# A change to a kernel

A Trainium2 kernel in raw Bass. Each change is traced through the code before it is run; then its result is given, and at the end why.

## The inputs

From the reference program:

~~~python
kernel_name = 'mk_macaron_d1_jaxref_r8_457fb9'
_drawn_inputs = setup_inputs
def setup_inputs(seed: int=0):
    np.random.seed(seed)
    _w = jnp.asarray
    def _L0_attn_setup():
        import jax, jax.numpy as jnp
        import numpy as np
        D_MODEL = 128
        NUM_HEADS = 16
        HEAD_DIM = D_MODEL // NUM_HEADS
        LN_EPS = 1e-05
        def _layernorm(x, gamma, beta):
            mu = jnp.mean(x, axis=-1, keepdims=True)
            var = jnp.mean(jnp.square(x - mu), axis=-1, keepdims=True)
            return (x - mu) * jax.lax.rsqrt(var + LN_EPS) * gamma + beta
        key = jax.random.key(seed)
        ks = jax.random.split(key, 7)
        B, S, D = (2, 256, D_MODEL)
        x = jax.random.normal(ks[0], (B, S, D), dtype=jnp.float32)
        lim1 = 1.0 / np.sqrt(D)
        W1 = jax.random.uniform(ks[1], (D, 4 * D), minval=-lim1, maxval=lim1, dtype=jnp.float32)
        b1 = jax.random.uniform(ks[2], (4 * D,), minval=-lim1, maxval=lim1, dtype=jnp.float32)
        W2 = jax.random.uniform(ks[3], (D, D), minval=-lim1, maxval=lim1, dtype=jnp.float32)
        b2 = jax.random.uniform(ks[4], (D,), minval=-lim1, maxval=lim1, dtype=jnp.float32)
        gamma = jnp.ones((D,), dtype=jnp.float32)
        beta = jnp.zeros((D,), dtype=jnp.float32)
        return {'x': x, 'W1': W1, 'b1': b1, 'W2': W2, 'b2': b2, 'gamma': gamma, 'beta': beta}
    _L0_attn_in = _L0_attn_setup()
    def _L0_ffn_setup():
        import jax, jax.numpy as jnp
        import numpy as np
        D_MODEL = 128
        D_FF = 512
        NUM_EXPERTS = 8
        TOP_K = 2
        B, S = (4, 512)
        key = jax.random.key(seed)
        ks = jax.random.split(key, 7)
        s_dm = 1.0 / np.sqrt(D_MODEL)
        s_ff = 1.0 / np.sqrt(D_FF)
        return {'x': jax.random.normal(ks[0], (B, S, D_MODEL), jnp.float32), 'router_w': jax.random.normal(ks[1], (D_MODEL, NUM_EXPERTS), jnp.float32) * s_dm, 'router_b': jnp.zeros((NUM_EXPERTS,), jnp.float32), 'w1': jax.random.normal(ks[2], (NUM_EXPERTS, D_MODEL, D_FF), jnp.float32) * s_dm, 'b1': jnp.zeros((NUM_EXPERTS, D_FF), jnp.float32), 'w2': jax.random.normal(ks[3], (NUM_EXPERTS, D_FF, D_MODEL), jnp.float32) * s_ff, 'b2': jnp.zeros((NUM_EXPERTS, D_MODEL), jnp.float32)}
    _L0_ffn_in = _L0_ffn_setup()
    _d = {'L0_attn_x': _L0_attn_in['x'], 'L0_attn_W1': _L0_attn_in['W1'], 'L0_attn_b1': _L0_attn_in['b1'], 'L0_attn_W2': _L0_attn_in['W2'], 'L0_attn_b2': _L0_attn_in['b2'], 'L0_attn_gamma': _L0_attn_in['gamma'], 'L0_attn_beta': _L0_attn_in['beta'], 'L0_ffn_router_w': _L0_ffn_in['router_w'], 'L0_ffn_router_b': _L0_ffn_in['router_b'], 'L0_ffn_w1': _L0_ffn_in['w1'], 'L0_ffn_b1': _L0_ffn_in['b1'], 'L0_ffn_w2': _L0_ffn_in['w2'], 'L0_ffn_b2': _L0_ffn_in['b2']}
    _x0 = _d['L0_attn_x']
    _d['L0_attn_x'] = jax.random.normal(jax.random.fold_in(jax.random.key(seed), 1), (8, 256, 128), dtype=_x0.dtype)
    del _x0
    return _d
def setup_inputs(seed=0):
    import zlib
    import numpy as np
    out = dict(_drawn_inputs(seed))
    spreads = {'L0_attn_gamma': (1.0, 0.2),
     'L0_attn_beta': (0.0, 0.1),
     'L0_ffn_router_b': (0.0, 0.1),
     'L0_ffn_b1': (0.0, 0.1),
     'L0_ffn_b2': (0.0, 0.1)}
    factors = {}
    for name, (base, spread) in spreads.items():
        noise = np.random.default_rng([zlib.crc32(name.encode()), seed]).standard_normal(out[name].shape)
        drawn = base * np.exp(spread * noise) if base else spread * noise
        out[name] = jnp.asarray(drawn.astype(out[name].dtype))
    for name, factor in factors.items():
        out[name] = (out[name] * factor).astype(out[name].dtype)
    return out
~~~

## The kernel

This version passes the check below. Parts that the changes do not touch are left out, as marked.

~~~python
from contextlib import ExitStack
import numpy as np
import concourse.bass as bass
from concourse import mybir
F32 = mybir.dt.float32
F32R = mybir.dt.float32r
F16 = mybir.dt.float16
BF16 = mybir.dt.bfloat16
I32 = mybir.dt.int32
U32 = mybir.dt.uint32
ALU = mybir.AluOpType
ACT = mybir.ActivationFunctionType
AX = mybir.AxisListType
P = 128
D = 128
BATCH, SEQ = 8, 256
TOKENS = BATCH * SEQ
TILES = TOKENS // P
TPB = SEQ // P
HEADS, HD = 16, 8
HG = 4
GROUPS = HEADS // HG
REP = 4
EXPERTS, FF = 8, 512
CHUNKS = FF // P
TOPK = 2
SLOT_TILES = 40
MAP_STEP = 8
RING = 4
AHEAD = 5
EPS = 1e-5
RSQRT_SEED = 0x5F3759DF
NEWTON = 3
C_W1, C_W2, C_B1, C_B2 = 0, FF, 2 * FF, 2 * FF + CHUNKS
RECORD = C_B2 + D
class Steps:
    def __init__(self, engine, semaphore):
        self.engine, self.semaphore, self.count, self.turn = engine, semaphore, 0, 0
    def mark(self, instruction):
        instruction.then_inc(self.semaphore, 1)
        self.count += 1
    def settle(self):
        self.engine.wait_ge(self.semaphore, self.turn + self.count)
    def done(self, instruction):
        self.mark(instruction)
        self.settle()
    def enter(self, i, per_turn):
        self.turn, self.start, self.per_turn = i * per_turn, self.count, per_turn
    def leave(self, turns):
        assert self.count - self.start == self.per_turn, (self.count - self.start, self.per_turn)
        self.count, self.turn = self.start + turns * self.per_turn, 0
def wait(engine, semaphore, value):
    if not isinstance(value, int) or value > 0:
        engine.wait_ge(semaphore, value)
def macaron(nc, x, W1, b1, W2, b2, gamma, beta, router_w, router_b, w1, fb1, w2, fb2, out):
    ctx = ExitStack()
    with ctx:
        def sb(name, shape, dt=F32):
            return ctx.enter_context(nc.sbuf_tensor(name, shape, dt))
        def sem(name):
            return ctx.enter_context(nc.semaphore(name))
        xn_rows = nc.dram_tensor("xn_rows", [TOKENS, D], F32).ap()
        y_rows = nc.dram_tensor("y_rows", [TOPK * TOKENS + SLOT_TILES * P, D], F32).ap()
        ident = sb("ident", [P, P])
        ones = sb("ones", [P, P])
        ones_h = sb("ones_h", [P, P], BF16)
        before = sb("before", [P, P], BF16)
# ... lines 68 to 87 left out
        spread = sb("spread", [P, 4, GROUPS, P], F32R)
        X = sb("X", [P, TILES, D])
# ... lines 90 to 94 left out
        LG = sb("LG", [P, TILES, EXPERTS])
# ... lines 96 to 116 left out
        YL = region[:].rearrange("p (t j d) -> p t j d", j=TOPK, d=D)
        A = region[:].rearrange("p (n j q) -> p n j q", j=HG, q=SEQ)
# ... lines 119 to 128 left out
        XG = sb("XG", [P, RING, D])
        XT = sb("XT", [P, RING, P])
        WB = sb("WB", [P, RING, RECORD])
        HT = sb("HT", [P, 2, CHUNKS, P])
        YG = sb("YG", [P, RING, D])
        XTr = HT[:].rearrange("p a c q -> p a (c q)")
        XA = sb("XA", [P, TPB, D])
        xt_hi = sb("xt_hi", [P, SEQ], F32R)
        xt_lo = sb("xt_lo", [P, SEQ], F32R)
        QK = sb("QK", [P, 2, SEQ])
        qk_hi = sb("qk_hi", [P, 2, SEQ], F32R)
        qk_lo = sb("qk_lo", [P, 2, SEQ], F32R)
        uv_pre = sb("uv_pre", [P, TPB, 2 * D])
        U = sb("U", [P, TILES, D])
        XN = U
        VP = sb("VP", [P, 2, TPB, D + 32])
        KS = sb("KS", [P, 2, GROUPS, SEQ], F32R)
        QS = sb("QS", [P, GROUPS, SEQ])
        QM = sb("QM", [P, 2, GROUPS, HG, SEQ], F32R)
        AT = sb("AT", [P, GROUPS, SEQ])
        Z = sb("Z", [P, TPB, D])
        YT = sb("YT", [P, TPB, P])
        zst = sb("zst", [P, TPB, 6])
        z_sum = sb("z_sum", [P, TPB])
        z_diff = sb("z_diff", [P, TPB])
        z_var = sb("z_var", [P, TPB])
# ... lines 155 to 157 left out
        Y = sb("Y", [P, TPB, D])
        PS = ctx.enter_context(nc.psum_tensor("PS", [P, 8, 512], F32))
        names = """made passed loaded router_in  bias_ps bias_out set_up spread_zero dve_own
            ln_x xn_ready x_t_ps x_t_out logits_ps tops_diff exp_top chosen_made counts_ps
            load_made map_ps src_staged xg_t_ps xt_ready w_staged up_ps gelu_out down_ps y_ready y_loaded
            dst_staged x_out x_final ln_ready xn_attn xa_ready x_biased xt_ps xt_split qk_ps qk_act uv_ps uv_biased uv_act qk_split rep_ps rep_out qm_ready
            s_ps s_act av_ps at_out z_ps z_gated z_centred yt_ps yt_out y_ps y_out stored stored_xn""".split()
        S = {n: sem(n) for n in names}
# ... lines 166 to 172 left out
        LOADS = 9
        MADE = 16
# ... lines 175 to 177 left out
        OWN_PER_PAIR = 2 * 17
        QTR = TILES // 4
# ... lines 180 to 199 left out
            def ffn(f):
                for c in range(4):
                    sp.wait_ge(S["xn_ready"], 4 * f + c + 1)
                    sp.dma_start(xn_rows[c * QTR * P:(c + 1) * QTR * P, :].rearrange("(t p) d -> p t d", p=P),
                                 XN[:, c * QTR:(c + 1) * QTR, :]).then_inc(S["stored_xn"], 16)
                for k in range(RING):
                    sp.wait_ge(scattered[k], 16 * (f + 1) * SLOT_TILES // RING)
                for c in range(4):
                    rows = y_rows[c * QTR * P * TOPK:(c + 1) * QTR * P * TOPK, :]
                    sp.dma_start(YL[:, c * QTR:(c + 1) * QTR, :, :],
                                 rows.rearrange("(t p j) d -> p t j d", p=P, j=TOPK)).then_inc(y_back[c], 16)
# ... lines 211 to 217 left out
        def _(pool):
            def make(ins):
                ins.then_inc(made, 1)
            make(pool.memset(ident[:], 0.0))
# ... lines 222 to 225 left out
            make(pool.memset(ones8[:], 1.0))
            make(pool.iota(iota[:], pattern=[[1, P]], base=0, channel_multiplier=0,
                           allow_small_or_imprecise_dtypes=True))
            make(pool.iota(token_id[:], pattern=[[P, TILES]], base=0, channel_multiplier=1,
                           allow_small_or_imprecise_dtypes=True))
            make(pool.iota(rank_of[:], pattern=[[-1, EXPERTS]], base=EXPERTS, channel_multiplier=0,
                           allow_small_or_imprecise_dtypes=True))
            make(pool.iota(spare_row[:], pattern=[[P, SLOT_TILES]], base=TOPK * TOKENS + 1, channel_multiplier=1,
                           allow_small_or_imprecise_dtypes=True))
            make(pool.memset(running[:, 0:1], 0.0))
            pool.wait_ge(made, 11)
            make(pool.affine_select(out=ident[:], in_=ident[:], compare_op=ALU.not_equal, fill=1.0, base=0,
                                    pattern=[[-1, P]], channel_multiplier=1))
            make(pool.affine_select(out=before[:], in_=before[:], compare_op=ALU.is_gt, fill=0.0, base=0,
                                    pattern=[[1, P]], channel_multiplier=-1))
            make(pool.memset(VP[:, :, :, D:D + 32], 0.0))
            make(pool.affine_select(out=quarter[:], in_=quarter[:], compare_op=ALU.is_ge, fill=0.0, base=0,
                                    pattern=[[-32, HG]], channel_multiplier=1))
            pool.wait_ge(made, MADE - 1)
            make(pool.affine_select(out=quarter[:], in_=quarter[:], compare_op=ALU.is_ge, fill=0.0, base=31,
                                    pattern=[[32, HG]], channel_multiplier=-1))
            pool.memset(spread[:].bitcast(F32), 0.0).then_inc(spread_zero, 1)
            pool.wait_ge(loaded, 16 * LOADS)
            pool.tensor_copy(beta_all[:], cols[:, 1:2].to_broadcast([P, P])).then_inc(set_up, 1)
            pool.tensor_scalar(w_out_g[:], w_out[:], cols[:, 0:1], 1.0, ALU.mult, ALU.mult).then_inc(set_up, 1)
            pool.tensor_copy(w_in_hi[:], w_in[:]).then_inc(set_up, 1)
            pool.wait_ge(set_up, 3)
            pool.tensor_tensor(w_in_lo[:], w_in[:], w_in_hi[:].bitcast(F32), ALU.subtract).then_inc(set_up, 1)
            pool.wait_ge(spread_zero, 1)
            pool.wait_ge(made, MADE)
            picks = ident[:].rearrange("p (h d) -> p h d", d=HD)
            for part, copies in enumerate(((0, 1), (2, 3), (0, 2), (1, 3))):
                to = spread[:, part, :, :].rearrange("p g (j r d) -> p (g j) r d", r=REP, d=HD)
                for r in copies:
                    last = pool.tensor_copy(to[:, :, r, :], picks)
            last.then_inc(set_up, 1)
            def ffn(f):
                n0, r0 = f * SLOT_TILES, f * (SLOT_TILES // RING)
                def gather(s, k):
                    pool.wait_ge(S["src_staged"], s + (n0 + 1))
                    pool.sem_inc(S["passed"], 1)
                    pool.indirect_dma_start(XG[:, k, :], None, xn_rows,
                                            bass.IndirectOffsetOnAxis(ap=src_s[k][:], axis=0)).then_inc(gathered[k], 16)
                def scatter(s, k):
                    pool.wait_ge(S["y_ready"], s + (n0 + 1))
                    pool.sem_inc(S["passed"], 1)
                    pool.indirect_dma_start(y_rows, bass.IndirectOffsetOnAxis(ap=dst_s[k][:], axis=0),
                                            YG[:, k, :], None).then_inc(scattered[k], 16)
                def group(g, is_last=False, before_last=False):
                    for k in range(RING):
                        if not is_last and not (before_last and k + AHEAD >= 2 * RING):
                            gather(g * RING + k + AHEAD, (k + AHEAD) % RING)
                        scatter(g * RING + k, k)
                pool.wait_ge(S["stored_xn"], 64 * (f + 1))
                for s in range(AHEAD):
                    gather(s, s % RING)
                group(0)
                with pool.Fori(1, SLOT_TILES // RING - 2) as g:
                    group(g)
                group(SLOT_TILES // RING - 2, before_last=True)
                group(SLOT_TILES // RING - 1, is_last=True)
            def masks(b, par):
                for r in range(2):
                    pool.wait_ge(S["rep_out"], b * 4 + (r + 1))
                    if r == 0:
                        wait(pool, S["s_ps"], (b - 1) * 8)
                    pool.sem_inc(S["passed"], 1)
                    for j in range(HG):
                        last = pool.tensor_scalar(QM[:, par, 2 * r:2 * r + 2, j, :], QS[:, 2 * r:2 * r + 2, :],
                                                  quarter[:, j:j + 1], 1.0, ALU.mult, ALU.mult)
                    last.then_inc(S["qm_ready"], 1)
            def prepare(b):
                wait(pool, S["xt_ps"], b)
                pool.sem_inc(S["passed"], 1)
                pool.tensor_copy(XA[:], XN[:, bass.ds(b * TPB, TPB), :]).then_inc(S["xa_ready"], 1)
            ffn(0)
            pool.wait_ge(S["xn_attn"], 1)
# ... lines 303 to 321 left out
        def _(pe):
            def keep_warm(n, bank=3):
                for _ in range(n):
                    pe.matmul(PS[:, bank, 0:P], ones[:], ones[:], start=True, stop=True)
# ... lines 326 to 342 left out
            def turn_rows(f, c):
                if f == 0:
                    pe.wait_ge(x_in[c], 16)
                else:
                    pe.wait_ge(S["x_final"], 1 if c < 3 else 2)
                wait(pe, S["x_t_out"], 4 * f + c - 1)
                for k in range(QTR):
                    mm = pe.transpose(PS[:, c % 2, k * P:(k + 1) * P], X[:, c * QTR + k, :], ident[:])
                mm.then_inc(S["x_t_ps"], 1)
            def router_products(f, c):
                pe.wait_ge(S["x_t_out"], 4 * f + c + 1)
                for k in range(QTR):
                    t = c * QTR + k
                    mm = pe.matmul(PS[:, 3, t * EXPERTS:(t + 1) * EXPERTS], XTr[:, c % 2, k * P:(k + 1) * P], rw[:],
                                   start=True, stop=True)
                mm.then_inc(S["logits_ps"], 1)
            def ffn(f):
                n0 = f * SLOT_TILES
# ... lines 361 to 375 left out
                for n in range(TOPK * TILES):
                    if n % MAP_STEP == 0:
                        pe.wait_ge(S["load_made"], (TOPK * TILES * f + n) // MAP_STEP + 1)
                    mm = pe.matmul(PS[:, 5, 0:2 * SLOT_TILES], in_tile[:, n, :],
                                   tile_load[:, n, :, :].rearrange("p a s -> p (a s)"),
                                   start=(n == 0), stop=(n == TOPK * TILES - 1))
                mm.then_inc(S["map_ps"], 1)
                keep_warm(12)
                if f == 0:
                    pe.wait_ge(bias_out, 5)
                def turn(s, k, g):
                    pe.wait_ge(gathered[k], (g + (f * SLOT_TILES // RING + 1)) * 16)
                    wait(pe, S["xt_ready"], s + (n0 - 1))
                    pe.transpose(PS[:, k % 2, 0:P], XG[:, k, :], ident[:]).then_inc(S["xg_t_ps"], 1)
                def up(s, k):
                    pe.wait_ge(S["xt_ready"], s + (n0 + 1))
                    pe.wait_ge(S["w_staged"], s + (n0 + 1))
                    wait(pe, S["gelu_out"], (s + (n0 - 1)) * CHUNKS)
                    for c in range(CHUNKS):
                        mm = pe.matmul(PS[:, 2 + k % 2, c * P:(c + 1) * P], WB[:, k, C_W1 + c:C_W1 + FF:CHUNKS],
                                       XT[:, k, :], start=True, stop=True)
                    mm.then_inc(S["up_ps"], 1)
                def down(s, k):
                    wait(pe, S["y_ready"], s + (n0 - 1))
                    for c in range(CHUNKS):
                        pe.wait_ge(S["gelu_out"], (s + n0) * CHUNKS + (c + 1))
                        mm = pe.matmul(PS[:, 4 + k % 2, 0:D], HT[:, k % 2, c, :],
                                       WB[:, k, C_W2 + c * D:C_W2 + (c + 1) * D],
                                       start=(c == 0), stop=(c == CHUNKS - 1))
                    mm.then_inc(S["down_ps"], 1)
                def group(g, is_last):
                    for k in range(RING):
# ... lines 408 to 419 left out
            def project(b, part):
                if part == "turn":
                    pe.wait_ge(S["xa_ready"], b + 1)
                    if isinstance(b, int) and b < 3:
                        wait(pe, S["rep_out"], 4 * (b - 1) + 3)
                    else:
                        pe.wait_ge(S["yt_out"], b - 2)
                    for t in range(TPB):
                        mm = pe.transpose(PS[:, 5, t * P:(t + 1) * P], XA[:, t, :], ident[:])
                    mm.then_inc(S["xt_ps"], 1)
                elif part == "qk":
                    pe.wait_ge(S["xt_split"], b + 1)
                    if isinstance(b, int) and b < 3:
                        wait(pe, S["rep_out"], 4 * b)
                    else:
                        pe.wait_ge(S["y_out"], b - 2)
                    for c in range(2):
                        q = slice((2 + c) * D, (3 + c) * D)
                        for n, (w, m) in enumerate(((w_in_hi, xt_hi), (w_in_hi, xt_lo), (w_in_lo, xt_hi))):
                            mm = pe.matmul(PS[:, 4, c * SEQ:(c + 1) * SEQ], w[:, q], m[:], start=(n == 0), stop=(n == 2))
                    mm.then_inc(S["qk_ps"], 1)
                else:
                    pe.wait_ge(S["rep_out"], b * 4 + 1)
                    wait(pe, S["z_gated"], b * 2 - 2)
                    for t in range(TPB):
                        q = slice(t * P, (t + 1) * P)
                        for n, (m, w) in enumerate(((xt_hi, w_in_hi), (xt_lo, w_in_hi), (xt_hi, w_in_lo))):
                            mm = pe.matmul(PS[:, 4, t * 2 * D:(t + 1) * 2 * D], m[:, q], w[:, 0:2 * D],
                                           start=(n == 0), stop=(n == 2))
                    mm.then_inc(S["uv_ps"], 1)
            def replicate(b, r):
                c, bank = r // 2, (4, 5, 5, 4)[r]
                if r == 0:
                    pe.wait_ge(S["qk_split"], b + 1)
                elif r == 1:
                    wait(pe, S["z_gated"], b * 2 - 3)
                elif r == 2:
                    pe.wait_ge(S["rep_out"], b * 4 + 2)
                else:
                    pe.wait_ge(S["uv_biased"], b + 1)
                for h in range(2):
                    g = 2 * (r % 2) + h
                    pe.matmul(PS[:, bank, h * SEQ:(h + 1) * SEQ], spread[:, 2 * c, g, :], qk_hi[:, c, :],
                              start=True, stop=False)
                    mm = pe.matmul(PS[:, bank, h * SEQ:(h + 1) * SEQ], spread[:, 2 * c + 1, g, :], qk_lo[:, c, :],
                                   start=False, stop=True)
                mm.then_inc(S["rep_ps"], 1)
            def scores(b, par, n):
                g, kt = n // 2, n % 2
                if n % 4 == 0:
                    pe.wait_ge(S["qm_ready"], b * 2 + (n // 4 + 1))
                    pe.wait_ge(S["rep_out"], b * 4 + (n // 4 + 3))
                wait(pe, S["s_act"], b * 8 + (n - 1))
                for h in range(2):
                    mm = pe.matmul(PS[:, 2 * (n % 2) + h, :], KS[:, par, g, kt * P:(kt + 1) * P],
                                   QM[:, par, g, 2 * h:2 * h + 2, :].rearrange("p j q -> p (j q)"),
                                   start=True, stop=True)
                mm.then_inc(S["s_ps"], 1)
            def attend(b, par, g):
                pe.wait_ge(S["uv_act"], b + 1)
                if g % 2 == 0:
                    wait(pe, S["at_out"], b * 2 + (g // 2 - 1))
                pe.wait_ge(S["s_act"], b * 8 + (2 * g + 2))
                for kt in range(TPB):
                    for j in range(HG):
                        h = (HG * g + j) * HD
                        mm = pe.matmul(PS[32 * j:32 * j + 32, 6 + g // 2, (g % 2) * SEQ:(g % 2 + 1) * SEQ],
                                       VP[:, par, kt, h:h + 32], A[:, (2 * g + kt) % 4, j, :],
                                       start=(kt == 0), stop=(kt == TPB - 1), tile_position=(0, 32 * j))
                mm.then_inc(S["av_ps"], 1)
            def back(b, t):
                if t == 0:
                    pe.wait_ge(S["at_out"], b * 2 + 2)
                if isinstance(b, int) and b >= BATCH - 2:
                    pe.wait_ge(S["y_out" if t else "yt_out"], b)
                elif t == 0:
                    pe.wait_ge(S["xt_split"], b + 3)
                else:
                    pe.wait_ge(S["rep_out"], b * 4 + 9)
                for g in range(GROUPS):
                    mm = pe.transpose(PS[:, 5 - t, g * P:(g + 1) * P], AT[:, g, t * P:(t + 1) * P], ident[:])
                mm.then_inc(S["z_ps"], 1)
            def output(b, part):
                if part == "turn":
                    pe.wait_ge(S["z_centred"], b + 1)
                    if not isinstance(b, int) or b < BATCH - 2:
                        pe.wait_ge(S["rep_out"], b * 4 + 11)
                    for t in range(TPB):
                        mm = pe.transpose(PS[:, 5, t * P:(t + 1) * P], Z[:, t, :], ident[:])
                    mm.then_inc(S["yt_ps"], 1)
                else:
                    pe.wait_ge(S["yt_out"], b + 1)
                    if not isinstance(b, int) or b < BATCH - 2:
                        pe.wait_ge(S["rep_out"], b * 4 + 12)
                    for t in range(TPB):
                        mm = pe.matmul(PS[:, 4, t * D:(t + 1) * D], YT[:, t, :], w_out_g[:], start=True, stop=True)
                    mm.then_inc(S["y_ps"], 1)
            def step(b, par, older=True, newer=2):
                scores(b, par, 0)
                scores(b, par, 1)
                if older:
                    attend(b - 1, 1 - par, 3)
                scores(b, par, 2)
                if newer:
                    replicate(b + 1, 0)
                attend(b, par, 0)
                if older:
                    back(b - 1, 0)
                scores(b, par, 3)
                if older:
                    back(b - 1, 1)
                if newer:
                    replicate(b + 1, 1)
                scores(b, par, 4)
                if newer:
                    project(b + 1, "uv")
                attend(b, par, 1)
                if newer:
                    replicate(b + 1, 2)
                scores(b, par, 5)
                if newer:
                    replicate(b + 1, 3)
                if older:
                    output(b - 1, "turn")
                scores(b, par, 6)
                if newer > 1:
                    project(b + 2, "turn")
                attend(b, par, 2)
                if older:
                    output(b - 1, "out")
                scores(b, par, 7)
                if newer > 1:
                    project(b + 2, "qk")
            def attention():
                pe.wait_ge(S["y_ready"], SLOT_TILES)
                pe.wait_ge(S["gelu_out"], SLOT_TILES * CHUNKS)
                pe.wait_ge(set_up, 5)
                pe.wait_ge(S["x_out"], 4)
                keep_warm(9)
                project(0, "turn")
                project(0, "qk")
                keep_warm(6)
                replicate(0, 0)
                replicate(0, 1)
                project(0, "uv")
                replicate(0, 2)
                replicate(0, 3)
                project(1, "turn")
                project(1, "qk")
                step(0, 0, older=False)
                step(1, 1)
                with pe.Fori(1, BATCH // 2 - 1) as i:
                    step(i * 2, 0)
                    step(i * 2 + 1, 1)
                step(BATCH - 2, 0, newer=1)
                step(BATCH - 1, 1, newer=0)
                b = BATCH - 1
                attend(b, 1, 3)
                pe.wait_ge(S["s_act"], 8 * BATCH)
                turn_rows(1, 0)
                back(b, 0)
                back(b, 1)
                turn_rows(1, 1)
                router_products(1, 0)
                turn_rows(1, 2)
                output(b, "turn")
                router_products(1, 1)
                output(b, "out")
                router_products(1, 2)
# ... lines 589 to 592 left out
        def _(act):
# ... lines 594 to 598 left out
            def ffn(f):
                n0 = f * SLOT_TILES
                for c in range(4):
                    act.wait_ge(S["x_t_ps"], 4 * f + c + 1)
                    wait(act, S["logits_ps"], 4 * f + c - 1)
                    act.copy(XTr[:, c % 2, :], PS[:, c % 2, :]).then_inc(S["x_t_out"], 1)
                def copy_biases():
                    for h in range(2):
                        act.wait_ge(bias_ps, h + 2)
                        act.copy(records[:, 4 * h:4 * h + 4, C_B2:RECORD],
                                 PS[:, h, :].rearrange("p (e d) -> p e d", d=D)).then_inc(bias_out, 1)
                    act.wait_ge(bias_ps, 4)
                    act.copy(uvb_all[:], PS[:, 2, 0:2 * D]).then_inc(bias_out, 1)
                    act.copy(yb_all[:], PS[:, 2, 2 * D:3 * D]).then_inc(bias_out, 1)
                act.wait_ge(S["ln_ready"], f + 1)
                for c in range(4):
                    for t in range(c * QTR, (c + 1) * QTR):
                        a = act.activation(XN[:, t, :], X[:, t, :], ACT.Identity, scale=rstd[:, t:t + 1],
                                           bias=shift[:, t:t + 1])
                    a.then_inc(S["xn_ready"], 1)
                act.wait_ge(S["tops_diff"], f + 1)
                act.activation(scr[1][:], scr[0][:], ACT.Exp).then_inc(S["exp_top"], 1)
                if f == 0:
                    copy_biases()
                def gelu(s, k):
                    wait(act, S["down_ps"], s + (n0 - 1))
                    act.wait_ge(S["up_ps"], s + (n0 + 1))
                    for c in range(CHUNKS):
                        act.activation(HT[:, k % 2, c, :], PS[:, 2 + k % 2, c * P:(c + 1) * P], ACT.Gelu,
                                       bias=WB[:, k, C_B1 + c:C_B1 + c + 1]).then_inc(S["gelu_out"], 1)
                for k in range(RING):
                    gelu(k, k)
                with act.Fori(1, SLOT_TILES // RING) as g:
                    for k in range(RING):
                        gelu(g * RING + k, k)
            def silu_scores(b, n):
                act.wait_ge(S["s_ps"], b * 8 + (n + 1))
                if n % 2 == 0:
                    wait(act, S["av_ps"], b * 4 + (n // 2 - 1))
                act.activation(A[:, n % 4, :, :].rearrange("p j q -> p (j q)"),
                               PS[:, 2 * (n % 2):2 * (n % 2) + 2, :].rearrange("p a q -> p (a q)"),
                               ACT.Silu).then_inc(S["s_act"], 1)
            def silu_qk(b):
                act.wait_ge(S["qk_ps"], b + 1)
                wait(act, S["qk_split"], b)
                for c in range(2):
                    a = act.activation(QK[:, c, :], PS[:, 4, c * SEQ:(c + 1) * SEQ], ACT.Silu, bias=cols[:, 4 + c:5 + c])
                a.then_inc(S["qk_act"], 1)
            def silu_uv(b, par):
                act.wait_ge(S["uv_biased"], b + 1)
                wait(act, S["av_ps"], (b - 1) * 4)
                act.activation(U[:, bass.ds(b * TPB, TPB), :], uv_pre[:, :, 0:D], ACT.Silu)
                act.activation(VP[:, par, :, 0:D], uv_pre[:, :, D:2 * D], ACT.Silu).then_inc(S["uv_act"], 1)
            def copy_keys(b, par, r):
                act.wait_ge(S["rep_ps"], b * 4 + (r + 1))
                wait(act, S["s_ps"], (b - 1) * 8)
                act.copy(KS[:, par, 2 * (r - 2):2 * (r - 1), :],
                         PS[:, 7 - r, :].rearrange("p (g q) -> p g q", g=2)).then_inc(S["rep_out"], 1)
            def step(b, par, newer=2):
                for n in range(5):
                    silu_scores(b, n)
                if newer:
                    copy_keys(b + 1, 1 - par, 2)
                silu_scores(b, 5)
                if newer:
                    copy_keys(b + 1, 1 - par, 3)
                silu_scores(b, 6)
                if newer:
                    silu_uv(b + 1, 1 - par)
                silu_scores(b, 7)
                if newer > 1:
                    silu_qk(b + 2)
# ... lines 671 to 685 left out
        def _(dve):
# ... lines 687 to 702 left out
            def tile_stats(t):
                return dve.bn_stats(stats[:, t, :], X[:, t, :])
            def coefficients():
                ln_coefficients(stats[:], mean[:], rstd[:], [w[:] for w in scr])
            def normalize_rows(first_t, end_t):
                for t in range(first_t, end_t):
                    n = dve.tensor_scalar(XN[:, t, :], X[:, t, :], mean[:, t:t + 1], rstd[:, t:t + 1],
                                          ALU.subtract, ALU.mult)
                n.then_inc(S["xn_attn"], 1)
            def ffn(f):
# ... lines 713 to 768 left out
                N = TOPK * TILES
# ... lines 770 to 800 left out
                def stage_src(s, k):
                    wait(dve, S["xg_t_ps"], s + (n0 - 3))
                    dve.tensor_copy(src_s[k][:], src_row[:, bass.ds(s, 1)]).then_inc(S["src_staged"], 1)
                def stage_weights(s, k):
                    wait(dve, S["y_ready"], s + (n0 - 3))
                    e = dve.value_load(tile_expert[0:1, bass.ds(s, 1)], min_val=0, max_val=EXPERTS - 1)
                    dve.tensor_copy(WB[:, k, :], records[:, bass.ds(e, 1), :].rearrange("p a r -> p (a r)")
                                    ).then_inc(S["w_staged"], 1)
                def evacuate_x(s, k):
                    dve.wait_ge(S["xg_t_ps"], s + (n0 + 1))
                    wait(dve, S["up_ps"], s + (n0 - 3))
                    dve.tensor_copy(XT[:, k, :], PS[:, k % 2, 0:P]).then_inc(S["xt_ready"], 1)
                def evacuate_y(s, k, g):
                    wait(dve, scattered[k], (g + f * (SLOT_TILES // RING)) * 16)
                    dve.tensor_copy(dst_s[k][:], dst_row[:, bass.ds(s, 1)]).then_inc(S["dst_staged"], 1)
                    dve.wait_ge(S["down_ps"], s + (n0 + 1))
                    dve.wait_ge(S["w_staged"], s + (n0 + 1))
                    dve.tensor_tensor(YG[:, k, :], PS[:, 4 + k % 2, 0:D], WB[:, k, C_B2:RECORD], ALU.add
                                      ).then_inc(S["y_ready"], 1)
# ... lines 820 to 866 left out
            def split_x(b):
                dve.wait_ge(S["xt_ps"], b + 1)
                wait(dve, S["uv_ps"], b)
                link(dve.tensor_copy(xt_hi[:], PS[:, 5, 0:SEQ]))
                dve.tensor_tensor(xt_lo[:], PS[:, 5, 0:SEQ], xt_hi[:].bitcast(F32), ALU.subtract).then_inc(S["xt_split"], 1)
            def split_qk_high(b):
                dve.wait_ge(S["qk_act"], b + 1)
                wait(dve, S["rep_ps"], b * 4)
                own.mark(dve.tensor_copy(qk_hi[:], QK[:]))
            def split_qk_low(b):
                own.settle()
                dve.tensor_tensor(qk_lo[:], QK[:], qk_hi[:].bitcast(F32), ALU.subtract).then_inc(S["qk_split"], 1)
            def bias_uv(b):
                dve.wait_ge(S["uv_ps"], b + 1)
                wait(dve, S["uv_act"], b)
                dve.tensor_tensor(uv_pre[:], PS[:, 4, :].rearrange("p (t d) -> p t d", t=TPB),
                                  uvb_all[:].unsqueeze(1).to_broadcast([P, TPB, 2 * D]), ALU.add).then_inc(S["uv_biased"], 1)
            def copy_queries(b, r):
                dve.wait_ge(S["rep_ps"], b * 4 + (r + 1))
                wait(dve, S["qm_ready"], b * 2 + (r - 1))
                dve.tensor_copy(QS[:, 2 * r:2 * r + 2, :], PS[:, 4 + r, :].rearrange("p (g q) -> p g q", g=2)
                                ).then_inc(S["rep_out"], 1)
            def copy_heads(b, h):
                dve.wait_ge(S["av_ps"], b * 4 + (2 * h + 2))
                wait(dve, S["z_ps"], b * 2)
                dve.tensor_copy(AT[:, 2 * h:2 * h + 2, :], PS[:, 6 + h, :].rearrange("p (g q) -> p g q", g=2)
                                ).then_inc(S["at_out"], 1)
            def gate(b, t):
                dve.wait_ge(S["z_ps"], b * 2 + (t + 1))
                if t == 0:
                    wait(dve, S["yt_ps"], b)
                heads = PS[:, 5 - t, :].rearrange("p (h r) -> p h r", r=32)[:, :, 0:HD]
                u = U[:, bass.ds(b * TPB + t, 1), :].rearrange("p a (h r) -> p (a h) r", r=HD)
                dve.scalar_tensor_tensor(out=Z[:, t, :].rearrange("p (h r) -> p h r", r=HD), in0=heads,
                                         scalar=0.5 / SEQ, in1=u, op0=ALU.mult, op1=ALU.mult).then_inc(S["z_gated"], 1)
            def z_stats(b):
                dve.wait_ge(S["z_gated"], b * 2 + 2)
                for t in range(TPB):
                    n = dve.bn_stats(zst[:, t, :], Z[:, t, :])
                own.mark(n)
            def z_sums():
                own.settle()
                dve.tensor_tensor(z_diff[:], zst[:, :, 1], zst[:, :, 4], ALU.subtract)
                dve.tensor_tensor(z_var[:], zst[:, :, 2], zst[:, :, 5], ALU.add)
                own.mark(dve.tensor_tensor(z_sum[:], zst[:, :, 1], zst[:, :, 4], ALU.add))
            def z_centre():
                own.settle()
                for t in range(TPB):
                    n = dve.tensor_scalar(Z[:, t, :], Z[:, t, :], 2.0, z_sum[:, t:t + 1], ALU.mult, ALU.subtract)
                n.then_inc(S["z_centred"], 1)
                dve.tensor_scalar(z_var[:], z_var[:], 4.0 / D, EPS, ALU.mult, ALU.add)
                own.mark(dve.tensor_tensor(z_diff[:], z_diff[:], z_diff[:], ALU.mult))
            def z_variance():
                own.settle()
                own.mark(dve.tensor_tensor(z_var[:], z_var[:], z_diff[:], ALU.add))
            def root_seed():
                own.settle()
                dve.tensor_scalar(z_half[:], z_var[:], -0.5, None, ALU.mult)
                own.mark(dve.tensor_scalar(z_rstd[:].bitcast(I32), z_var[:].bitcast(I32), -0.5, float(RSQRT_SEED),
                                           ALU.mult, ALU.add))
            def root_square():
                own.settle()
                own.mark(dve.tensor_tensor(z_step[:], z_rstd[:], z_rstd[:], ALU.mult))
            def root_scale():
                own.settle()
                own.mark(dve.tensor_tensor(z_step[:], z_step[:], z_half[:], ALU.mult))
            def root_refine():
                own.settle()
                own.mark(dve.scalar_tensor_tensor(out=z_rstd[:], in0=z_step[:], scalar=1.5, in1=z_rstd[:],
                                                  op0=ALU.add, op1=ALU.mult))
            def copy_yt(b):
                dve.wait_ge(S["yt_ps"], b + 1)
                wait(dve, S["y_ps"], b)
                dve.tensor_copy(YT[:], PS[:, 5, 0:SEQ].rearrange("p (t d) -> p t d", t=TPB)).then_inc(S["yt_out"], 1)
            def copy_y(b):
                dve.wait_ge(S["y_ps"], b + 1)
                dve.tensor_copy(Y[:], PS[:, 4, 0:TPB * D].rearrange("p (t d) -> p t d", t=TPB)).then_inc(S["y_out"], 1)
            def add_y(b):
                own.settle()
                dve.wait_ge(S["y_out"], b + 1)
                dve.wait_ge(S["x_biased"], 1)
                for t in range(TPB):
                    xt = X[:, bass.ds(b * TPB + t, 1), :].rearrange("p a d -> p (a d)")
                    n = dve.scalar_tensor_tensor(out=xt, in0=Y[:, t, :], scalar=z_rstd[:, t:t + 1], in1=xt,
                                                 op0=ALU.mult, op1=ALU.add)
                own.mark(n)
            def step(b, older=True, newer=2, root=True):
                if older:
                    copy_heads(b - 1, 1)
                if root:
                    root_square()
                if newer:
                    copy_queries(b + 1, 0)
                if root:
                    root_scale()
                if older:
                    gate(b - 1, 0)
                if root:
                    root_refine()
                if older:
                    gate(b - 1, 1)
                if root:
                    root_square()
                if older:
                    z_stats(b - 1)
                if newer:
                    copy_queries(b + 1, 1)
                if root:
                    root_scale()
                if older:
                    z_sums()
                if root:
                    root_refine()
                if root:
                    root_square()
                if newer:
                    bias_uv(b + 1)
                if older:
                    z_centre()
                if root:
                    root_scale()
                copy_heads(b, 0)
                if older:
                    z_variance()
                if root:
                    root_refine()
                if older:
                    copy_yt(b - 1)
                if newer > 1:
                    split_x(b + 2)
                if root:
                    add_y(b - 2)
                if older:
                    root_seed()
                    copy_y(b - 1)
                if newer > 1:
                    split_qk_high(b + 2)
                    split_qk_low(b + 2)
            def root():
                for _ in range(NEWTON):
                    root_square()
                    root_scale()
                    root_refine()
            def attention():
                split_x(0)
                normalize_rows(TPB, 4 * TPB)
                split_qk_high(0)
                split_qk_low(0)
                normalize_rows(4 * TPB, TILES)
                copy_queries(0, 0)
                copy_queries(0, 1)
                bias_uv(0)
                split_x(1)
                split_qk_high(1)
                split_qk_low(1)
                step(0, older=False, root=False)
                step(1, root=False)
                with dve.Fori(0, BATCH // 2 - 2) as i:
                    own.enter(i, OWN_PER_PAIR)
                    step(i * 2 + 2)
                    step(i * 2 + 3)
                own.leave(BATCH // 2 - 2)
                step(BATCH - 2, newer=1)
                step(BATCH - 1, newer=0)
                b = BATCH - 1
                own.settle()
                dve.sem_inc(S["x_final"], 1)
                copy_heads(b, 1)
                gate(b, 0)
                gate(b, 1)
                z_stats(b)
                z_sums()
                z_centre()
                z_variance()
                copy_yt(b)
                root()
                add_y(b - 1)
                root_seed()
                for n in range(NEWTON):
                    root_square()
                    tile_stats(4 * n)
                    root_scale()
                    tile_stats(4 * n + 1)
                    root_refine()
                    tile_stats(4 * n + 2)
                    tile_stats(4 * n + 3)
                copy_y(b)
                add_y(b)
                own.settle()
                dve.sem_inc(S["x_final"], 1)
                for t in range(TILES - 2 * TPB, TILES):
                    n = tile_stats(t)
                link(n)
# ... lines 1060 to 1063 left out
INPUTS = ["L0_attn_x", "L0_attn_W1", "L0_attn_b1", "L0_attn_W2", "L0_attn_b2", "L0_attn_gamma", "L0_attn_beta",
          "L0_ffn_router_w", "L0_ffn_router_b", "L0_ffn_w1", "L0_ffn_b1", "L0_ffn_w2", "L0_ffn_b2"]
def kernel(**inputs):
# ... lines 1067 to 1070 left out
    for name in INPUTS:
# ... lines 1072 to 1075 left out
        args.append(nc.dram_tensor(f"in_{name}", a.shape, mybir.dt.from_np(a.dtype), kind="ExternalInput").ap())
    args.append(nc.dram_tensor("out", (TOKENS, D), F32, kind="ExternalOutput").ap())
# ... lines 1078 to 1081 left out
~~~

## The check

Each version is built for the chip and then run in the instruction-level simulator with its race detector on. The run must end, and the outputs must be finite and agree with the reference within bounds. A version can fail by a data race, a semaphore race, a deadlock, NaN or inf, wrong values, a read of memory that it has not written, or a refusal by the build. The simulator fills memory that was never written with NaN and refuses most reads of bytes that still belong to an earlier tile.

## Change 1, to the kernel above

~~~diff
--- before.py
+++ after.py
@@ -28,6 +28,7 @@
 MAP_STEP = 8
 RING = 4
 AHEAD = 5
+V_STEP = HG * 32 + HD
 EPS = 1e-5
 RSQRT_SEED = 0x5F3759DF
 NEWTON = 3
@@ -141,11 +142,11 @@
         uv_pre = sb("uv_pre", [P, TPB, 2 * D])
         U = sb("U", [P, TILES, D])
         XN = U
-        VP = sb("VP", [P, 2, TPB, D + 32])
+        VP = sb("VP", [P, 2, TPB, GROUPS * V_STEP])
         KS = sb("KS", [P, 2, GROUPS, SEQ], F32R)
         QS = sb("QS", [P, GROUPS, SEQ])
         QM = sb("QM", [P, 2, GROUPS, HG, SEQ], F32R)
-        AT = sb("AT", [P, GROUPS, SEQ])
+        AT = sb("AT", [P, SEQ])
         Z = sb("Z", [P, TPB, D])
         YT = sb("YT", [P, TPB, P])
         zst = sb("zst", [P, TPB, 6])
@@ -238,7 +239,7 @@
                                     pattern=[[-1, P]], channel_multiplier=1))
             make(pool.affine_select(out=before[:], in_=before[:], compare_op=ALU.is_gt, fill=0.0, base=0,
                                     pattern=[[1, P]], channel_multiplier=-1))
-            make(pool.memset(VP[:, :, :, D:D + 32], 0.0))
+            make(pool.memset(VP[:], 0.0))
             make(pool.affine_select(out=quarter[:], in_=quarter[:], compare_op=ALU.is_ge, fill=0.0, base=0,
                                     pattern=[[-32, HG]], channel_multiplier=1))
             pool.wait_ge(made, MADE - 1)
@@ -440,7 +441,6 @@
                     mm.then_inc(S["qk_ps"], 1)
                 else:
                     pe.wait_ge(S["rep_out"], b * 4 + 1)
-                    wait(pe, S["z_gated"], b * 2 - 2)
                     for t in range(TPB):
                         q = slice(t * P, (t + 1) * P)
                         for n, (m, w) in enumerate(((xt_hi, w_in_hi), (xt_lo, w_in_hi), (xt_hi, w_in_lo))):
@@ -451,8 +451,6 @@
                 c, bank = r // 2, (4, 5, 5, 4)[r]
                 if r == 0:
                     pe.wait_ge(S["qk_split"], b + 1)
-                elif r == 1:
-                    wait(pe, S["z_gated"], b * 2 - 3)
                 elif r == 2:
                     pe.wait_ge(S["rep_out"], b * 4 + 2)
                 else:
@@ -476,34 +474,31 @@
                                    start=True, stop=True)
                 mm.then_inc(S["s_ps"], 1)
             def attend(b, par, g):
-                pe.wait_ge(S["uv_act"], b + 1)
-                if g % 2 == 0:
-                    wait(pe, S["at_out"], b * 2 + (g // 2 - 1))
+                if g == 0:
+                    pe.wait_ge(S["uv_act"], b + 1)
+                    wait(pe, S["at_out"], b)
                 pe.wait_ge(S["s_act"], b * 8 + (2 * g + 2))
                 for kt in range(TPB):
                     for j in range(HG):
-                        h = (HG * g + j) * HD
-                        mm = pe.matmul(PS[32 * j:32 * j + 32, 6 + g // 2, (g % 2) * SEQ:(g % 2 + 1) * SEQ],
+                        h = (HG * g + j) * 32
+                        mm = pe.matmul(PS[32 * j:32 * j + 32, 6, 0:SEQ],
                                        VP[:, par, kt, h:h + 32], A[:, (2 * g + kt) % 4, j, :],
-                                       start=(kt == 0), stop=(kt == TPB - 1), tile_position=(0, 32 * j))
+                                       start=(g == 0 and kt == 0), stop=(g == GROUPS - 1 and kt == TPB - 1),
+                                       tile_position=(0, 32 * j))
                 mm.then_inc(S["av_ps"], 1)
-            def back(b, t):
-                if t == 0:
-                    pe.wait_ge(S["at_out"], b * 2 + 2)
-                if isinstance(b, int) and b >= BATCH - 2:
-                    pe.wait_ge(S["y_out" if t else "yt_out"], b)
-                elif t == 0:
-                    pe.wait_ge(S["xt_split"], b + 3)
-                else:
-                    pe.wait_ge(S["rep_out"], b * 4 + 9)
-                for g in range(GROUPS):
-                    mm = pe.transpose(PS[:, 5 - t, g * P:(g + 1) * P], AT[:, g, t * P:(t + 1) * P], ident[:])
+            def back(b):
+                pe.wait_ge(S["at_out"], b + 1)
+                wait(pe, S["z_gated"], b * 2)
+                for t in range(TPB):
+                    mm = pe.transpose(PS[:, 7, t * P:(t + 1) * P], AT[:, t * P:(t + 1) * P], ident[:])
                 mm.then_inc(S["z_ps"], 1)
             def output(b, part):
                 if part == "turn":
                     pe.wait_ge(S["z_centred"], b + 1)
                     if not isinstance(b, int) or b < BATCH - 2:
                         pe.wait_ge(S["rep_out"], b * 4 + 11)
+                    else:
+                        pe.wait_ge(S["yt_out"], b)
                     for t in range(TPB):
                         mm = pe.transpose(PS[:, 5, t * P:(t + 1) * P], Z[:, t, :], ident[:])
                     mm.then_inc(S["yt_ps"], 1)
@@ -511,6 +506,8 @@
                     pe.wait_ge(S["yt_out"], b + 1)
                     if not isinstance(b, int) or b < BATCH - 2:
                         pe.wait_ge(S["rep_out"], b * 4 + 12)
+                    else:
+                        pe.wait_ge(S["y_out"], b)
                     for t in range(TPB):
                         mm = pe.matmul(PS[:, 4, t * D:(t + 1) * D], YT[:, t, :], w_out_g[:], start=True, stop=True)
                     mm.then_inc(S["y_ps"], 1)
@@ -524,10 +521,8 @@
                     replicate(b + 1, 0)
                 attend(b, par, 0)
                 if older:
-                    back(b - 1, 0)
+                    back(b - 1)
                 scores(b, par, 3)
-                if older:
-                    back(b - 1, 1)
                 if newer:
                     replicate(b + 1, 1)
                 scores(b, par, 4)
@@ -577,8 +572,7 @@
                 attend(b, 1, 3)
                 pe.wait_ge(S["s_act"], 8 * BATCH)
                 turn_rows(1, 0)
-                back(b, 0)
-                back(b, 1)
+                back(b)
                 turn_rows(1, 1)
                 router_products(1, 0)
                 turn_rows(1, 2)
@@ -648,7 +642,11 @@
                 act.wait_ge(S["uv_biased"], b + 1)
                 wait(act, S["av_ps"], (b - 1) * 4)
                 act.activation(U[:, bass.ds(b * TPB, TPB), :], uv_pre[:, :, 0:D], ACT.Silu)
-                act.activation(VP[:, par, :, 0:D], uv_pre[:, :, D:2 * D], ACT.Silu).then_inc(S["uv_act"], 1)
+                for t in range(TPB):
+                    to = VP[:, par, t, :].rearrange("p (g s) -> p g s", s=V_STEP)[:, :, 0:HG * 32]
+                    a = act.activation(to.rearrange("p g (j r) -> p g j r", r=32)[:, :, :, 0:HD],
+                                       uv_pre[:, t, D:2 * D].rearrange("p (g j r) -> p g j r", j=HG, r=HD), ACT.Silu)
+                a.then_inc(S["uv_act"], 1)
             def copy_keys(b, par, r):
                 act.wait_ge(S["rep_ps"], b * 4 + (r + 1))
                 wait(act, S["s_ps"], (b - 1) * 8)
@@ -886,18 +884,17 @@
                 wait(dve, S["qm_ready"], b * 2 + (r - 1))
                 dve.tensor_copy(QS[:, 2 * r:2 * r + 2, :], PS[:, 4 + r, :].rearrange("p (g q) -> p g q", g=2)
                                 ).then_inc(S["rep_out"], 1)
-            def copy_heads(b, h):
-                dve.wait_ge(S["av_ps"], b * 4 + (2 * h + 2))
-                wait(dve, S["z_ps"], b * 2)
-                dve.tensor_copy(AT[:, 2 * h:2 * h + 2, :], PS[:, 6 + h, :].rearrange("p (g q) -> p g q", g=2)
-                                ).then_inc(S["at_out"], 1)
+            def copy_heads(b):
+                dve.wait_ge(S["av_ps"], b * 4 + 4)
+                wait(dve, S["z_ps"], b)
+                dve.tensor_copy(AT[:], PS[:, 6, 0:SEQ]).then_inc(S["at_out"], 1)
             def gate(b, t):
-                dve.wait_ge(S["z_ps"], b * 2 + (t + 1))
+                dve.wait_ge(S["z_ps"], b + 1)
                 if t == 0:
                     wait(dve, S["yt_ps"], b)
-                heads = PS[:, 5 - t, :].rearrange("p (h r) -> p h r", r=32)[:, :, 0:HD]
-                u = U[:, bass.ds(b * TPB + t, 1), :].rearrange("p a (h r) -> p (a h) r", r=HD)
-                dve.scalar_tensor_tensor(out=Z[:, t, :].rearrange("p (h r) -> p h r", r=HD), in0=heads,
+                heads = PS[:, 7, t * P:(t + 1) * P].rearrange("p (j g r) -> p g j r", g=GROUPS, r=HD)
+                u = U[:, bass.ds(b * TPB + t, 1), :].rearrange("p a (g j r) -> p (a g) j r", j=HG, r=HD)
+                dve.scalar_tensor_tensor(out=Z[:, t, :].rearrange("p (g j r) -> p g j r", j=HG, r=HD), in0=heads,
                                          scalar=0.5 / SEQ, in1=u, op0=ALU.mult, op1=ALU.mult).then_inc(S["z_gated"], 1)
             def z_stats(b):
                 dve.wait_ge(S["z_gated"], b * 2 + 2)
@@ -952,7 +949,7 @@
                 own.mark(n)
             def step(b, older=True, newer=2, root=True):
                 if older:
-                    copy_heads(b - 1, 1)
+                    copy_heads(b - 1)
                 if root:
                     root_square()
                 if newer:
@@ -985,7 +982,6 @@
                     z_centre()
                 if root:
                     root_scale()
-                copy_heads(b, 0)
                 if older:
                     z_variance()
                 if root:
@@ -1031,7 +1027,7 @@
                 b = BATCH - 1
                 own.settle()
                 dve.sem_inc(S["x_final"], 1)
-                copy_heads(b, 1)
+                copy_heads(b)
                 gate(b, 0)
                 gate(b, 1)
                 z_stats(b)
~~~

### Trace

1. Hunks, in order.
 - `V_STEP` = 4*32+8 = 136.
 - `VP` goes from [P,2,2,160] to [P,2,2,544]; `AT` from [P,4,256] to [P,256].
 - Pool: the memset covers all of `VP`.
 - PE `project` "uv" and `replicate` r=1: their `z_gated` waits go (banks 4, 5).
 - `attend`: bank 6 only, one accumulation over four groups; `uv_act` and `at_out` waited at g=0.
 - `back`: one call, bank 7, one `z_ps` per batch, new `z_gated` wait.
 - `output`: new `yt_out`/`y_out` waits for the last two batches.
 - ACT `silu_uv`: two strided writes into `VP`.
 - DVE `copy_heads`: one per batch from bank 6; `gate` reads bank 7 with permuted indices; the mid-step `copy_heads(b, 0)` goes.

2. Space. `VP` grows from 2560 to 8704 bytes per partition, `AT` shrinks from 4096 to 1024: net +3072. Many allocations are left out, so no total can be formed; the growth is small.

3. Does each V window hold its own head and zeros? Head (g,j) is written at 136g+32j, 8 wide. The read is `h = (HG * g + j) * 32`, that is 128g+32j, 32 wide. The offset inside the window is 8g: 0, 8, 16, 24. For (3,3) the data is at 504..511 and the window is 480..511. The next head in a group lies 32 further on, and for (1,0) the preceding (0,3) data at 96..103 lies below 128. For (2,3), window 352..383, the next data (3,0) starts at 408. Each window therefore has one head and 24 zero columns.

4. Are the zeros written, and before ACT's data? `pool.memset(VP[:], 0.0)` now overlaps the columns that ACT writes, unlike before. It increments `made`; the number of `make` calls is unchanged. Pool does `pool.wait_ge(made, MADE)` before the last `set_up` increment (3+1+1 = 5). PE waits `set_up` 5 in `attention`, then issues `uv_ps`; DVE `bias_uv` waits that; ACT waits `uv_biased`. That chain puts the memset before the first `silu_uv`.

5. ACT operand: `VP[:, par, t, :]` viewed as p,4,136, cut to 128, then p,4,4,32, cut to 8: three free dims with steps 136, 32, 1. The source covers 128 contiguous elements as g,j,r. The Trainium skill (SBUF page) takes partitions from dim 0 and lets later dims be element steps, in a 4-D layout; no later step leaves the partition row. Both activations precede the increment on the second in ACT's in-order queue.
 VP reuse: `silu_uv(b+1)` waits `av_ps` >= 4b, so all four `attend(b-1, ·)` calls on that parity are done.

6. Accumulation in bank 6. Does one quadrant's `start` clear another's bits? The PSUM page limits the clearing to the written 32-partition quadrants of that bank. Output j occupies exactly quadrant 32j. Per quadrant there are eight matmuls: g=0,kt=0 starts, the other seven add. Between groups PE writes only banks 0-5 and 7: scores 0-3, project, replicate and output 4/5, back 7. Thus row 32j+8g+r gets head 4g+j plus zeros from the other groups. All 128 rows of 256 columns are written.

7. Bank 6 reuse and `AT`. `attend(b,·,0)` waits `at_out` >= b, i.e. `copy_heads(b-1)` done. That copy waits `av_ps` >= 4b, produced by `attend(b-1,·,3)` earlier in PE's step(b), and `z_ps` >= b-1, from `back(b-2)` in PE's step(b-1). Trip b=1: `av_ps` 4, no `z_ps` wait; b=4: 16 and 3; tail `copy_heads(7)`: 32 and 7. The `z_ps` wait also protects `AT` from overwrite.

8. Bank 7. `back(b)` waits `at_out` b+1 and `z_gated` 2b, so both gates of batch b-1 have finished reading. `gate(b,t)` waits `z_ps` b+1, given once on the second transpose; matmuls complete in order. For b=0 the wait vanishes, and no printed attention access precedes it in bank 7. Earlier use by the left-out part of `ffn` cannot be read, but PE waits on `y_ready`, `gelu_out` and `x_out` before attention.

9. Index check in `gate`. A transposed column is 32j+8g+r; "p (j g r) -> p g j r" gives steps 8, 32, 1. `u` and `Z` use (g j r) = 8(4g+j)+r, the head order of `uv_pre`. Values match. One PSUM tensor input and one SBUF input are within DVE's rule, and three free dims agree with three-D patterns.

10. Removed wait at `replicate` r=1, bank 5. Who last used it? `project(b+1,"turn")`, read by `split_x(b+1)`; PE waited `xt_split` before `project` "qk". The preceding `output` "turn" was closed by `yt_out` before that project. `back` no longer writes bank 5. Closed for step(1) and for the loop alike.

11. Removed wait at "uv", bank 4. `rep_out` >= 4(b+1)+1 shows that `copy_queries(b+1,0)` has read bank 4. ACT's read of the qk product precedes `qk_act`, which precedes the `qk_split` that r=0 waited on. `back` no longer writes bank 4 either.

12. `output` for b = 6, 7. `output(5)` is an int below 6 and waits `rep_out` 31 and 32, covering the keys of batch 7. `output(6)` waits `yt_out` 6 and `y_out` 6, covering `copy_yt(5)` and `copy_y(5)`. `output(7)` waits 7 and 7, from DVE step(7). Without these additions the old `back` waits would be missing; they are replaced.

13. Deadlock? Take step(2). PE: scores 0, 1, attend(1,3) → DVE copy_heads(1). PE: replicate(3,0) → copy_queries(3,0). PE: attend(2,0) needs `at_out` 2, given; back(1) needs `z_gated` 2, from DVE step(1). DVE gates then get `z_ps` 2. PE replicate(3,1) precedes DVE's `copy_queries(3,1)`. ACT's silu_scores(2,4) needs `av_ps` 9, from attend(2,0). DVE reaches copy_heads(1) after split_qk(3), whose product PE issued at the end of step(1). In step(0) attend(0,0) has no `at_out` wait. Tail: DVE gives `x_final` 1 before copy_heads(7), so `turn_rows(1,0)` proceeds, then back(7). No cycle appears.

14. Own counter. `copy_heads` never marked `own`, so 17 marks per step and `OWN_PER_PAIR` hold. Without the mid copy, `z_variance` still begins with `own.settle()`, as the tail's z_centre/z_variance pair also does.

15. Left-out lines could mention `at_out` or `z_ps`; none printed does. The riskiest new access is the whole-`VP` memset against `silu_uv`, closed by `pool.wait_ge(made, MADE)` and PE's `set_up` 5; next is the shared bank 6, closed by `wait(pe, S["at_out"], b)`. The forecast is a pass.

Verdict before the run: it passes the check (chance of passing: 88 in 100).

### Result

The version was refused by the build.

~~~text
AssertionError: scalar_tensor_tensor: in0 lowers to [[4096, 128], [8, 4], [32, 4], [1, 8]], which has 3 free dimensions of more than one element; the compiler back end takes at most two besides the partition dimension (contiguous dimensions merge: slice or rearrange the operand so that they do, or issue one scalar_tensor_tensor per outer index) (the compiler back end: "ScalarTensorTensor instruction requires 2D or 3D inputs")
  line 1058, in _: attention()
  line 1019, in attention: step(1, root=False)
  line 960, in step: gate(b - 1, 0)
  line 897, in gate: dve.scalar_tensor_tensor(out=Z[:, t, :].rearrange("p (g j r) -> p g j r", j=HG, r=HD), in0=heads,
~~~

## Trying a fix

The message refuses `scalar_tensor_tensor` in `gate`, reached from `step(1, root=False)`: `in0` has free dimensions [8, 4], [32, 4], [1, 8], and the limit is two. They come from the changed line `heads = ... .rearrange("p (j g r) -> p g j r", ...)`. A column of bank 7 is 32j+8g+r, so steps 8, 32 and 1 in the order g, j, r cannot merge. `Z` and `u` lie at 32g+8j+r, contiguous, and do merge. The old `heads` had only steps 32 and 1. A repair can keep this permutation with at most two free dimensions per operand. Fixing g leaves [32, 4], [1, 8], so four instructions per tile do it, with one `z_gated` increment on the last; reordering the heads elsewhere would also touch masks and keys. The other printed `scalar_tensor_tensor` calls have plain operands.

~~~diff
--- before.py
+++ after.py
@@ -893,8 +893,12 @@
                 if t == 0:
                     wait(dve, S["yt_ps"], b)
-                heads = PS[:, 7, t * P:(t + 1) * P].rearrange("p (j g r) -> p g j r", g=GROUPS, r=HD)
-                u = U[:, bass.ds(b * TPB + t, 1), :].rearrange("p a (g j r) -> p (a g) j r", j=HG, r=HD)
-                dve.scalar_tensor_tensor(out=Z[:, t, :].rearrange("p (g j r) -> p g j r", j=HG, r=HD), in0=heads,
-                                         scalar=0.5 / SEQ, in1=u, op0=ALU.mult, op1=ALU.mult).then_inc(S["z_gated"], 1)
+                heads = PS[:, 7, t * P:(t + 1) * P].rearrange("p (j q) -> p j q", q=32)
+                u = U[:, bass.ds(b * TPB + t, 1), :].rearrange("p a (h r) -> p (a h) r", r=HD)
+                z = Z[:, t, :].rearrange("p (h r) -> p h r", r=HD)
+                for g in range(GROUPS):
+                    n = dve.scalar_tensor_tensor(out=z[:, g * HG:(g + 1) * HG, :], in0=heads[:, :, g * HD:(g + 1) * HD],
+                                                 scalar=0.5 / SEQ, in1=u[:, g * HG:(g + 1) * HG, :],
+                                                 op0=ALU.mult, op1=ALU.mult)
+                n.then_inc(S["z_gated"], 1)
             def z_stats(b):
                 dve.wait_ge(S["z_gated"], b * 2 + 2)
~~~

Each call reads four runs of eight columns, 32 apart, and pairs them with 32 contiguous elements of `U` and `Z`, so two free dimensions suffice and the head order stays. The last of four calls on one in-order queue carries the increment, so every `z_gated` count and `OWN_PER_PAIR` hold. The build had already passed allocation and the ACT block. What remains is a fault in the new bank use that only the run can show; a pass is likely. Chance of passing: 88 in 100.

The patched version deadlocked.

~~~text
DeadlockException: Deadlock detected!
simulate(): machine quiescent with 47 timeline(s) still parked — deadlock:
  core 0 I-1130: parked on DeviceAcquire { device: Engine { engine: PE, component: WAIT_STAGE }, role: OTHER, parts: DeviceParts { mask: 65535, mode: 0 } }
  core 0 I-1130: parked on SemWait { wait: SyncWait { sync_type: semaphore, id: 141, ant_name: Some("uv_biased"), wait_mode: sem_ge_imm, wait_value: Some(1), wait_reg: None }, receive_overhead_ns: 29 }
  core 0 I-1131: parked on DeviceAcquire { device: Engine { engine: PE, component: WAIT_STAGE }, role: OTHER, parts: DeviceParts { mask: 65535, mode: 0 } }
  core 0 I-1132: parked on DeviceAcquire { device: Engine { engine: PE, component: WAIT_STAGE }, role: OTHER, parts: DeviceParts { mask: 65535, mode: 0 } }
[cut]
~~~

### A second try, on top of the first

The first fault is gone; another one that it hid now shows. The message, cut after three entries, has PE parked on `uv_biased` >= 1. In `replicate` the change deleted the branch `elif r == 1:` together with its `z_gated` wait, so r = 1 now falls into `else:` and waits `uv_biased` >= b + 1. In `attention`, `replicate(0, 1)` comes before `project(0, "uv")`. That projection raises `uv_ps` to 1, `bias_uv(0)` waits for it, and only `bias_uv(0)` raises `uv_biased` to 1. PE therefore waits for its own later work. A repair has to leave r = 1 without this wait and keep it for r = 3, whose bank 4 `bias_uv` reads. Naming r = 3 in the last branch does so. No other printed branch chain lost an arm.

~~~diff
--- before.py
+++ after.py
@@ -454,5 +454,5 @@
                 elif r == 2:
                     pe.wait_ge(S["rep_out"], b * 4 + 2)
-                else:
+                elif r == 3:
                     pe.wait_ge(S["uv_biased"], b + 1)
                 for h in range(2):
~~~

`replicate(0, 1)` now follows `replicate(0, 0)` without a wait, `project(0, "uv")` is reached, and `uv_biased` can rise before r = 3 asks for it. Bank 5 stays safe at r = 1: its last reader is `split_x(b)`, which PE awaited through `xt_split` in `project`. The run stopped before any score, so `VP`, banks 6 and 7 and the four-part `gate` are still untried, and a hidden fault there is the remaining risk. Chance of passing: 87 in 100.

The patched version passed the check.

The pass confirms that the build accepts the four-part `gate` and that `elif r == 3:` ends the deadlock; the patched version was not run on a chip. The patch cures both faults for the check and gives up one instruction per tile for four. In the first try "would also touch masks" is false: `quarter` selects by slot j, so only the order in `picks` and in the value source of `silu_uv` would change. Its "What remains is a fault in the new bank use that only the run can show" is false too: what remained was the wait of `replicate(0, 1)`, and the printed code shows it. In the second try "cut after three entries" is a miscount: four entries are printed.

## Why change 1 failed

The deciding rule comes from the build's message: `scalar_tensor_tensor` takes at most two free dimensions besides the partition, after contiguous ones merge. Before the change the padding of each head to 32 columns kept `heads` within it.

The second rule: an in-order queue must not wait for an increment that needs its own later work. The branch `elif r == 1:` had kept `replicate(0, 1)` out of the `else`.

On a chip. The build refuses this version, so no program exists and nothing reaches a chip.

The trace in hindsight. Step 9 went wrong: "three free dims agree with three-D patterns". It had an index order with the steps 8, 32, 1 but assumed that a three-D limit leaves the partition uncounted; the message counts the partition among the three. Step 5's three free dims on ACT are not contradicted: the patched version keeps them there, so the limit belongs to the instruction.

Step 13, "No cycle appears", is also false, as the deadlock of the first try showed. Step 10's argument about the reuse of bank 5 holds, but it overlooked what else the deletion does: it looked at the wait that was removed and not at the branch that r = 1 then enters. The remaining `else` and the call order in `attention` show it before any run.

To carry over. When a change permutes an operand of `scalar_tensor_tensor`, write out each operand's steps and counts, merge what is contiguous, and allow at most two free dimensions besides the partition. When a branch of an `if`/`elif` chain is deleted, trace which branch its case now enters.
